# A change to a kernel

A Trainium2 kernel in raw Bass. Each change is traced through the code before it is run; then its result is given, and at the end why.

## The inputs

From the reference program:

~~~python
kernel_name = 'mk_flamingo_gated_d4_seqx_r4_754fd3'
~~~

The reference program's inputs, by name, type and shape:

~~~text
x: float32 [2, 1024, 256]
ctx_1024: float32 [2, 77, 256]
fside_BxSxS2_0: float32 [2, 1024, 77]
mask_Bx1xSxS2_ff0: float32 [2, 1, 1024, 77]
mask_Bx1x1xS2_ff0: float32 [2, 1, 1, 77]
mask_Bx1xSxS2_ik1: int32 [2, 1, 1024, 77]
g_xattn: float32 [4]
g_ffn: float32 [4]
L0_xattn_wq: float32 [256, 16, 64]
L0_xattn_wk: float32 [256, 16, 64]
L0_xattn_wv: float32 [256, 16, 64]
L0_xattn_wo: float32 [16, 64, 256]
L0_ffn_qweights: int32 [6, 256, 256]
L0_ffn_scales: float32 [6, 256, 16]
L0_ffn_biases: float32 [6, 256]
L0_ffn_lora_a: float32 [6, 32, 256]
L0_ffn_lora_b: float32 [6, 256, 32]
L0_ffn_ln_gamma: float32 [3, 256]
L0_ffn_ln_beta: float32 [3, 256]
L1_xattn_Wq: float32 [4, 256, 16, 64]
L1_xattn_Wk: float32 [4, 256, 16, 64]
L1_xattn_Wv: float32 [4, 256, 16, 64]
L1_xattn_Wo: float32 [4, 16, 64, 256]
L1_xattn_Wth: float32 [4, 1, 32]
L1_xattn_bth: float32 [4, 32]
L1_xattn_Wto: float32 [4, 32, 1]
L1_xattn_bto: float32 [4, 1]
L1_xattn_Wf1: float32 [4, 256, 1024]
L1_xattn_bf1: float32 [4, 1024]
L1_xattn_Wf2: float32 [4, 1024, 256]
L1_xattn_bf2: float32 [4, 256]
L1_ffn_gate_w: float32 [8, 256]
L1_ffn_gate_b: float32 [8]
L1_ffn_rms_w: float32 [8]
L1_ffn_w1: float32 [8, 256, 512]
L1_ffn_b1: float32 [8, 512]
L1_ffn_w2: float32 [8, 512, 256]
L1_ffn_b2: float32 [8, 256]
L2_xattn_Wv: float32 [16, 16]
L2_xattn_Wk: float32 [16, 16]
L2_xattn_Wq: float32 [16, 16]
L2_xattn_Wo: float32 [256, 256]
L2_xattn_bo: float32 [256]
L2_ffn_gate_w: float32 [256, 8]
L2_ffn_sh_gate: float32 [256, 512]
L2_ffn_sh_up: float32 [256, 512]
L2_ffn_sh_down: float32 [512, 256]
L2_ffn_rt_gate: float32 [8, 256, 512]
L2_ffn_rt_up: float32 [8, 256, 512]
L2_ffn_rt_down: float32 [8, 512, 256]
L3_xattn_Wq: float32 [256, 256]
L3_xattn_bq: float32 [256]
L3_xattn_Wk: float32 [256, 256]
L3_xattn_bk: float32 [256]
L3_xattn_Wv: float32 [256, 256]
L3_xattn_bv: float32 [256]
L3_xattn_Wo: float32 [256, 256]
L3_xattn_bo: float32 [256]
L3_ffn_g1: float32 [256]
L3_ffn_g2: float32 [256]
L3_ffn_w_down: float32 [256, 128]
L3_ffn_wq: float32 [128, 128]
L3_ffn_wk: float32 [128, 128]
L3_ffn_wv: float32 [128, 128]
L3_ffn_w_up: float32 [128, 256]
L3_ffn_router_w: float32 [256, 8]
L3_ffn_w1: float32 [8, 256, 512]
L3_ffn_w2: float32 [8, 512, 256]
L3_ffn_w3: float32 [8, 256, 512]
~~~

## The kernel

This version passes the check below. Parts that the changes do not touch are left out, as marked.

~~~python
from contextlib import ExitStack
import numpy as np
import concourse.bass as bass
from concourse import mybir
from concourse.alu_op_type import AluOpType as ALU
F32 = mybir.dt.float32
I32 = mybir.dt.int32
BF16 = mybir.dt.bfloat16
ACT = mybir.ActivationFunctionType
AX = mybir.AxisListType
P = 128
B, S, D = 2, 1024, 256
KD = D // P
TB = S // P
NT = B * TB
H, S2 = 16, 77
HK = H * S2
CH = -(-HK // P)
LASTROWS = HK - (CH - 1) * P
HE = H * 64
NTE = HE // P
PAIR = 2 * S2
VPAD = P + PAIR
CTX = B * S2
E, F = 8, 512
FC = F // P
GRP = 512
TG = GRP // P
NG = NT // TG
NEG = -1.0e30
BANK = 512
HD3 = 8
STOP = None
class Queue:
    def __init__(self, eng, sem, step=1):
        self.eng, self.sem, self.step, self.count, self.seen = eng, sem, step, 0, {}
    def wait(self, *marks):
        for mark in marks:
            if mark is None:
                continue
            queue, value = mark
            if self.seen.get(id(queue), 0) < value:
                self.eng.wait_ge(queue.sem, value)
                self.seen[id(queue)] = value
    def mark(self, ins):
        ins.then_inc(self.sem, self.step)
        self.count += self.step
        return (self, self.count)
    def last(self):
        return (self, self.count) if self.count else None
    def __call__(self, build, *after):
        self.wait(self.last(), *after)
        return self.mark(build(self.eng))
class Lane(Queue):
    def __init__(self, sem):
        super().__init__(None, sem, 16)
def program(nc, a, out):
    with ExitStack() as ctx:
        build(nc, ctx, a, out)
def build(nc, ctx, a, out):
    def sb(name, shape, dt=F32):
        return ctx.enter_context(nc.sbuf_tensor(name, shape, dt))
    def sem(name):
        return ctx.enter_context(nc.semaphore(name))
    def scratch(name, shape, dt=F32):
        return nc.dram_tensor(name, shape, dt, kind="Internal").ap()
    PE = Queue(nc.tensor, sem("pe_done"))
    V = Queue(nc.vector, sem("vector_done"))
    A = Queue(nc.scalar, sem("scalar_done"))
    G = Queue(nc.gpsimd, sem("gpsimd_done"))
    SP = Queue(nc.sync, sem("sync_unused"))
    dma_lanes = [Lane(sem(f"dma_{n}_landed")) for n in "abcdefghij"]
    dma_a, dma_b, dma_c, dma_d, dma_e, dma_f, *more_lanes = dma_lanes
    lanes = [PE, V, A, G, *dma_lanes]
    def load(lane, dst, src, *after, columns=False):
        SP.wait(*after)
        return lane.mark(SP.eng.dma_start(dst, src, allow_slow_non_contiguous=columns))
    ahead = dma_f
    def fence(spare=None):
        for lane in dma_lanes:
            if lane is not spare:
                SP.wait(lane.last())
        for q in (PE, V, A, G):
            q.wait(q.last())
        nc.all_engine_barrier()
        for q in lanes:
            if q.count and q is not spare:
                nc.vector.sem_clear(q.sem)
        nc.all_engine_barrier()
        for q in lanes:
            if q is not spare:
                q.count = 0
        for q in (PE, V, A, G, SP):
            q.seen = {}
    x = sb("x", [P, NT, D])
    inner = sb("inner", [P, NT, D])
    Kt = sb("Kt", [P, B, KD, HK])
    Vt = sb("Vt", [P, B, CH, D])
    weights = sb("weights", [P, 4 * 2048])
    expert_w = sb("expert_w", [P, 2 * 3072])
    prep = sb("prep", [P, 2048 + NTE * B * PAIR + B * (NTE * VPAD + P)])
    shared = sb("shared", [P, 2 * HK + 2 * CH * P])
    prob = shared[:, 0:2 * HK].rearrange("p (n c) -> p n c", n=2)
    probT = shared[:, 2 * HK:].rearrange("p (n c m) -> p n c m", n=2, c=CH)
    xnT = shared[:, 0:KD * NT * P].rearrange("p (k n) -> p k n", k=KD)
    bias = sb("bias", [P, NT, S2])
    ctxT = sb("ctxT", [P, KD, CTX])
    ident = sb("ident", [P, P])
    block = sb("block", [P, 8])
    ones = sb("ones", [P, P])
    small = sb("small", [P, 880])
    bn6 = sb("bn6", [P, NT, 6])
    meanvar = sb("meanvar", [P, NT, 2])
    rstd = sb("rstd", [P, NT])
    gates = sb("gates", [P, NT, E])
    tanh_g = sb("tanh_g", [P, 8])
    xn = sb("xn", [P, 2, D])
    xnTt = sb("xnTt", [P, 2, KD, P])
    qTt = sb("qTt", [P, 2, KD, P])
    row = sb("row", [P, 2, 64])
    psum = ctx.enter_context(nc.psum_tensor("psum", [P, 8, BANK], F32))
    flat = psum[:, :, :].rearrange("p b c -> p (b c)")
    sT = inner[:, :, :].rearrange("p t d -> p (t d)").rearrange("p (k n) -> p k n", k=KD)
    def bcast(src, n):
        return src.rearrange("(o n) -> o n", o=1).to_broadcast([P, n])
    fside = sb("fside", [P, NT, S2])
    for bt in range(B):
        load(dma_a, x[:, bt * TB:(bt + 1) * TB, :], a["x"][bt].rearrange("(t p) d -> p t d", p=P))
    graw = small[:, 0:8]
    load(dma_b, graw[:, 0:4], bcast(a["g_xattn"], 4))
    load(dma_b, graw[:, 4:8], bcast(a["g_ffn"], 4))
    ctx_rows = prep[:, 0:2 * D].rearrange("p (k d) -> p k d", k=2)
    ctx_flat = a["ctx_1024"].rearrange("b s d -> (b s) d")
    load(dma_b, ctx_rows[:, 0, :], ctx_flat[0:P])
# ... lines 135 to 151 left out
    collected = set()
    def collect(src, tile):
        return V(lambda e: e.bn_stats(bn6[:, tile, :], src[:, tile, :]))
    def statistics(src, inside=None, outside=None):
        if id(src) not in collected:
            for t in range(NT):
                collect(src, t)
        V.wait(V.last())
        for t in range(NT):
            V.mark(nc.vector.bn_aggr(meanvar[:, t, :], bn6[:, t, :]))
        reciprocal_root(meanvar[:, :, 1], inside, outside)
    def reciprocal_root(var, inside, outside):
        V(lambda e: e.tensor_scalar(rstd[:, :], var, inside or 0.0, None, ALU.add))
        r = A(lambda e: e.activation(rstd[:, :], rstd[:, :], ACT.Sqrt), V.last())
        V.wait(r)
        if outside:
            V(lambda e: e.tensor_scalar(rstd[:, :], rstd[:, :], outside, None, ALU.add))
        V(lambda e: e.reciprocal(rstd[:, :], rstd[:, :]))
    def normalise(dst, src, t, *after):
        return V(lambda e: e.tensor_scalar(dst, src[:, t, :], meanvar[:, t, 0:1], rstd[:, bass.ds(t, 1)],
                                           ALU.subtract, ALU.mult), *after)
    def turn(src, dst_psum, *after):
        PE.wait(*after)
        for k in range(KD):
            ins = nc.tensor.transpose(dst_psum[:, k * P:(k + 1) * P], src[:, k * P:(k + 1) * P],
                                      ident[:, :])
        return PE.mark(ins)
    class Ring:
        def __init__(self, banks):
            self.banks, self.free, self.n = banks, [None] * len(banks), -1
        def take(self):
            self.n = (self.n + 1) % len(self.banks)
            return self.banks[self.n], self.free[self.n]
        def give(self, mark):
            self.free[self.n] = mark
    WqT = prep[:, 0:2048].rearrange("p (t d) -> p t d", t=NTE)
# ... lines 188 to 190 left out
    def clear_expanded():
        half = prep.shape[1] // 2
        G(lambda e: e.memset(prep[:, 0:half], 0.0))
        V(lambda e: e.memset(prep[:, half:], 0.0))
        fence()
    def fetch_wide(lane, wq, wk, wv, wo):
        for n, w in enumerate((wq, wk, wv)):
            load(lane, weights[:, n * 2048:(n + 1) * 2048].rearrange("p (k n) -> p k n", k=KD), w)
        return load(lane, weights[:, 6144:8192].rearrange("p (t d) -> p t d", t=NTE), wo)
    def prepare_wide(landed=None):
# ... lines 201 to 204 left out
        ring = Ring(list(range(8)))
        for w, scale, dst in ((Wk, 0.125, lambda t, i: kexp[64 * i:64 * i + 64, t, :, S2 * i:S2 * i + S2]),
                                      (Wv, 1.0, lambda t, i: vexp[64 * i:64 * i + 64, :, t * VPAD + P + S2 * i:t * VPAD + P + S2 * i + S2])):
# ... lines 208 to 229 left out
        for t in range(NTE):
            for k in range(KD):
                bank, free = ring.take()
                PE.wait(turned, kv_done, free)
                m = PE.mark(nc.tensor.matmul(psum[:, bank, 0:B * PAIR], WqT[:, t, k * P:(k + 1) * P],
                                             kexp[:, t, :, :].rearrange("p b c -> p (b c)"), start=True, stop=True))
# ... lines 236 to 254 left out
        ring = Ring([4, 5, 6, 7])
# ... lines 256 to 284 left out
    WIDE = [[(n * BANK, min(BANK, HK - n * BANK), [(0, n * BANK), (1, n * BANK)])] for n in range(3)]
    HALF = 8 * S2
    NARROW = [[(0, BANK, [(0, 0)])],
              [(BANK, HALF - BANK, [(0, BANK)]), (HALF, 2 * BANK - HALF, [(1, 0)])],
              [(2 * BANK, HK - 2 * BANK, [(1, 2 * BANK - HALF)])]]
    def attention(stream, pieces, scale, biased, gate, project=None):
        with nc.Fori(0, B) as bt:
# ... lines 292 to 298 left out
            def normal(t):
                return normalise(xn[:, t % 2, :], stream, bt * TB + t, xn_read[t % 2])
            def turn_tile(t, n):
                par = t % 2
                so = flat[:, (6 + par) * BANK:(6 + par) * BANK + D]
                tr = turn(xn[:, par, :], so, n, xt_read[par], free_o[par])
                xn_read[par] = tr
                return tr
            def keep_tile(t, tr):
                par = t % 2
                so = flat[:, (6 + par) * BANK:(6 + par) * BANK + D]
                cp = A(lambda e: e.copy(xnTt[:, par, :, :].rearrange("p k c -> p (k c)"), so), tr, lhs_read[par])
                xt_read[par] = cp
                return cp
            def queries(t, cp):
                par = t % 2
                if project is not None:
                    cp = project(par, flat[:, (6 + par) * BANK:(6 + par) * BANK + D], cp)
                    xt_read[par] = cp
                return cp
# ... lines 319 to 345 left out
            def share(t, ex):
                par = t % 2
                Pb = prob[:, par, :].rearrange("p (h c) -> p h c", h=H)
                total = row[:, par, H:2 * H]
                V(lambda e: e.tensor_reduce(total, Pb, AX.X, ALU.add), ex)
                V(lambda e: e.reciprocal(total, total))
                return V(lambda e: e.tensor_tensor(Pb, Pb, total.unsqueeze(2).to_broadcast([P, H, S2]), ALU.mult))
            def turn_probabilities(t, ready):
                par = t % 2
                base = par * 3 * BANK
                PE.wait(ready)
                marks = []
                for b0 in range(0, CH, 4):
# ... lines 359 to 386 left out
            def residual(t, m):
                o = flat[:, (6 + t % 2) * BANK + D:(6 + t % 2) * BANK + 2 * D]
                tile = bt * TB + t
                free_o[t % 2] = V(lambda e: e.scalar_tensor_tensor(stream[:, tile, :], o, gate, stream[:, tile, :],
                                                                   ALU.mult, ALU.add), m)
                collect(stream, tile)
# ... lines 393 to 411 left out
    def slot(s):
        w = expert_w[:, s * 3072:(s + 1) * 3072]
        return (w[:, 0:1024].rearrange("p (k f) -> p k f", k=KD), w[:, 1024:2048].rearrange("p (k f) -> p k f", k=KD),
                w[:, 2048:3072].rearrange("p (f d) -> p f d", f=FC))
    bias1 = sb("bias1", [P, 2, FC])
    hidden = prep[:, 0:4 * GRP].rearrange("p (n c) -> p n c", n=4)
    gated_tmp = prep[:, 4 * GRP:6 * GRP].rearrange("p (n c) -> p n c", n=2)
    def fresh_state():
        return {"ring": Ring([0, 1, 2, 3]), "hid": [None] * 4, "y": [None, None], "n": 0, "tmp": [None, None]}
    def experts(acc, slots, func, gated, xT, gate_of, state=None, last=None, feed=None, between=None):
        state = state or fresh_state()
        hring = state["ring"]
        def first(s, landed, g, f):
            w1, w3, _ = slot(s)
            n = state["n"]
            state["n"] += 1
            outs = []
            for w in ((w1, w3) if gated else (w1,)):
                bank, free = hring.take()
                i = hring.n
                PE.wait(free, landed)
                for k in range(KD):
                    ins = nc.tensor.matmul(psum[:, bank, :], w[:, k, f * P:(f + 1) * P],
                                           xT(s)[:, k, g * GRP:(g + 1) * GRP], start=(k == 0), stop=(k == KD - 1))
                outs.append((bank, i, PE.mark(ins)))
            h = hidden[:, n % 4, :]
            if gated:
                (b0, i0, m0), (b1, i1, m1) = outs
                tm = gated_tmp[:, n % 2, :]
                r = A(lambda e: e.activation(tm, psum[:, b0, :], func), m0, state["tmp"][n % 2])
                hring.free[i0] = r
                r = V(lambda e: e.tensor_tensor(h, psum[:, b1, :], tm, ALU.mult), m1, r, state["hid"][n % 4])
                hring.free[i1] = r
                state["tmp"][n % 2] = r
            else:
                b0, i0, m0 = outs[0]
                r = A(lambda e: e.activation(h, psum[:, b0, :], func, bias=bias1[:, s, f:f + 1]),
                      m0, state["hid"][n % 4], landed)
                hring.free[i0] = r
            return n, r
        def second(s, g, f, n, ready):
            _, _, w2 = slot(s)
            y = flat[:, (4 + 2 * (g % 2)) * BANK:(6 + 2 * (g % 2)) * BANK]
            PE.wait(ready, state["y"][g % 2] if f == 0 else None)
            for t in range(TG):
                ins = nc.tensor.matmul(y[:, t * D:(t + 1) * D], hidden[:, n % 4, t * P:(t + 1) * P], w2[:, f, :],
                                       start=(f == 0 and t % 2 == 0), stop=(f == FC - 1), skip_group_check=True)
            m = PE.mark(ins)
            state["hid"][n % 4] = m
            if f == FC - 1:
                for t in range(TG):
                    tile = g * TG + t
                    state["y"][g % 2] = V(lambda e: e.scalar_tensor_tensor(
                        acc[:, tile, :], y[:, t * D:(t + 1) * D], gate_of(s, tile), acc[:, tile, :],
                        ALU.mult, ALU.add), m)
                    if s == last:
                        collect(acc, tile)
        behind = None
# ... lines 470 to 482 left out
        second(*behind)
    def fetch_expert(lane, s, w1, w3, w2, b1, *after):
        to1, to3, to2 = slot(s)
        load(lane, to1, w1.rearrange("(k p) f -> p k f", p=P), *after)
        if w3 is not None:
            load(lane, to3, w3.rearrange("(k p) f -> p k f", p=P))
        if b1 is not None:
            load(lane, bias1[:, s, :], b1.rearrange("(f p) -> p f", p=P), columns=True)
        return load(lane, to2, w2.rearrange("(f p) d -> p f d", p=P))
    def expert_pairs(acc, fetch, func, gated, xT, gate_of):
        with nc.Fori(0, E // 2) as i:
            state = fresh_state()
            got1 = fetch(dma_b, 1, 2 * i + 1)
            experts(acc, [(0, None)], func, gated, xT, lambda s, tile: gate_of(2 * i, tile), state)
            fetch(dma_a, 0, (2 * i + 2) % E, PE.last(), A.last())
            experts(acc, [(1, got1)], func, gated, xT, lambda s, tile: gate_of(2 * i + 1, tile), state, last=1)
            fence(spare=ahead)
        collected.add(id(acc))
    def feed_input(src, dst, per_tile=None, gain=None):
        with nc.Fori(0, B) as bt:
            xn_read = [None, None]
            read = [None, None]
            for t in range(TB):
                par = t % 2
                tile = bt * TB + t
                bank = flat[:, par * BANK:(par + 1) * BANK]
                n = normalise(xn[:, par, :], src, tile, xn_read[par])
                tr = turn(xn[:, par, :], bank[:, 0:D], n, read[par])
                xn_read[par] = tr
                A.wait(tr)
                if gain is None:
                    read[par] = A(lambda e: e.copy(dst[:, :, bass.ds(tile * P, P)],
                                                   bank[:, 0:D].rearrange("p (k c) -> p k c", k=KD)))
                else:
                    for k in range(KD):
                        read[par] = A(lambda e: e.mul(dst[:, k, bass.ds(tile * P, P)], bank[:, k * P:(k + 1) * P],
                                                      gain[:, k:k + 1]))
                if per_tile:
                    read[par] = per_tile(tile, par, bank, read[par])
            fence(spare=ahead)
    logits = sb("logits", [P, NT, E])
    wide = small[:, 0:4 * NT * E].rearrange("p (n t e) -> p n t e", n=4, e=E)
    w_gate = small[:, 4 * NT * E:4 * NT * E + KD * E].rearrange("p (k e) -> p k e", k=KD)
    b_gate = small[0:1, 4 * NT * E + KD * E:4 * NT * E + KD * E + E]
    def router(with_bias, gain=None):
        def work(tile, par, bank, after):
            A.wait(after)
            if gain is None:
                A(lambda e: e.copy(xnTt[:, par, :, :].rearrange("p k c -> p (k c)"), bank[:, 0:D]))
            else:
                for k in range(KD):
                    A(lambda e: e.mul(xnTt[:, par, k, :], bank[:, k * P:(k + 1) * P], gain[:, k:k + 1]))
            PE.wait(A.last())
            o = bank[:, D:D + E]
            if with_bias:
                nc.tensor.matmul(o, ones[0:1, :], b_gate, start=True, stop=False)
            for k in range(KD):
                ins = nc.tensor.matmul(o, xnTt[:, par, k, :], w_gate[:, k, :], start=(k == 0 and not with_bias),
                                       stop=(k == KD - 1))
            return A(lambda e: e.copy(logits[:, tile, :], o), PE.mark(ins))
        return work
    def over(v):
        return v.unsqueeze(2).to_broadcast([P, NT, E])
    def first_best(best, scores_, top, order):
        V(lambda e: e.tensor_reduce(top, scores_, AX.X, ALU.max))
        V(lambda e: e.tensor_tensor(best, scores_, over(top), ALU.is_equal))
        V(lambda e: e.tensor_tensor(best, best, order.unsqueeze(1).to_broadcast([P, NT, E]), ALU.mult))
        V(lambda e: e.tensor_reduce(rank[:, :], best, AX.X, ALU.max))
        V(lambda e: e.tensor_tensor(best, best, over(rank[:, :]), ALU.is_equal))
    rank = sb("rank", [P, NT])
    top_a = sb("top_a", [P, NT])
    top_b = sb("top_b", [P, NT])
    order = sb("order", [P, E])
    def descending():
        for e_ in range(E):
            G(lambda e: e.memset(order[:, e_:e_ + 1], float(E - e_)))
    def finish():
        o = None
        for bt in range(B):
            o = load(dma_a, out[bt].rearrange("(t p) d -> p t d", p=P), x[:, bt * TB:(bt + 1) * TB, :])
        SP.wait(o)
    def head64(ap):
        return ap.rearrange("(k p) n h -> p k (n h)", p=P)
    def begins(stage):
        return STOP is None or (STOP[1] < stage <= STOP[0])
    if begins(0):
        load(dma_c, bias[:, :, :], a["mask_Bx1xSxS2_ff0"][:, 0].rearrange("b (t p) s -> p (b t) s", p=P))
        fetch_wide(dma_d, head64(a["L0_xattn_wq"]), head64(a["L0_xattn_wk"]), head64(a["L0_xattn_wv"]),
                   a["L0_xattn_wo"].rearrange("n h d -> (n h) d").rearrange("(t p) d -> p t d", p=P))
        clear_expanded()
        prepare_wide()
        statistics(x, 1e-5)
        fence()
        attention(x, WIDE, 1.0, True, tanh_g[:, 0:1])
    def quantised_ffn():
        NL, R = 6, 32
        WT = expert_w[:, 0:NL * 2 * D].rearrange("p (j k o) -> p j k o", j=NL, k=KD)
        q = expert_w[:, NL * 2 * D:2 * NL * 2 * D].bitcast(I32).rearrange("p (j h d) -> p j h d", j=NL, h=2)
        z = prep[:, 0:NT * D].rearrange("p (t d) -> p t d", t=NT)
        rest = prep[:, NT * D:]
        sc = rest[:, 0:192].rearrange("p (j h g) -> p j h g", j=NL, h=2)
        lb = rest[:, 192:576].rearrange("p (j h r) -> p j h r", j=NL, h=2)
# ... lines 585 to 593 left out
        load(dma_b, la, a["L0_ffn_lora_a"].rearrange("j r d -> r j d"))
        load(dma_b, brow, a["L0_ffn_biases"].rearrange("(o j) d -> o j d", o=1).to_broadcast([P, NL, D]))
        for blk in range(3):
            load(dma_b, gamma[:, blk, :], a["L0_ffn_ln_gamma"][blk].rearrange("(k p) -> p k", p=P), columns=True)
            l_s = load(dma_b, beta[:, blk, :], a["L0_ffn_ln_beta"][blk].rearrange("(k p) -> p k", p=P), columns=True)
        statistics(x, 1e-5)
        for t in range(NT):
            normalise(inner[:, t, :], x, t)
        ring = Ring([0, 1, 2, 3, 4, 5, 6, 7])
        V.wait(l_q, l_s)
        PE.wait(l_s)
        lb_read, wf_read = [None, None], [None, None]
        for n in range(2 * NL):
            j, h, i = n // 2, n % 2, n % 2
            bank, free = ring.take()
            PE.wait(free)
            m = PE.mark(nc.tensor.transpose(psum[0:R, bank, 0:P], lb[:, j, h, :], ident[:, :]))
# ... lines 611 to 678 left out
    def decoder():
        K = 32
# ... lines 681 to 688 left out
            def __init__(self, layer):
                def vector_of(name, n):
                    return a[name][layer].rearrange("(o n) -> o n", o=1).to_broadcast([P, n])
                load(dma_e, wth, a["L1_xattn_Wth"][layer].to_broadcast([P, K]))
                load(dma_e, bth, vector_of("L1_xattn_bth", K))
                load(dma_e, wto, a["L1_xattn_Wto"][layer].rearrange("k o -> o k").to_broadcast([P, K]), columns=True)
                self.got = load(dma_e, bto[:, 0:1], vector_of("L1_xattn_bto", 1), columns=True)
                self.j, self.used = -1, [None, None]
# ... lines 697 to 762 left out
    def one_gate_experts():
        gw = small[0:E, 600:600 + D]
        b2 = small[0:E, 600:600 + D]
        def fetch(lane, s, e, *after):
            return fetch_expert(lane, s, a["L1_ffn_w1"][e], None, a["L1_ffn_w2"][e], a["L1_ffn_b1"][e], *after)
        fetch(ahead, 0, 0)
# ... lines 769 to 798 left out
        for t in range(NT):
            V(lambda e: e.scalar_tensor_tensor(x[:, t, :], psum[:, 0, 0:D], gates[:, t, 0:1], x[:, t, :],
                                               ALU.mult, ALU.add), m)
        fence()
        expert_pairs(x, fetch, ACT.Gelu, False, lambda s: xnT, lambda e, tile: gates[:, tile, 0:1])
    rms_w = sb("rms_w", [P, E])
    if begins(3):
        one_gate_experts()
    def block_diagonal(dst, lhs, rhs, bank, landed):
        PE.wait(landed)
        m = PE.mark(nc.tensor.matmul(psum[:, bank, 0:P], lhs, rhs, start=True, stop=True))
        b3 = block[:, :].unsqueeze(2).to_broadcast([P, 8, 16])
        V(lambda e: e.tensor_tensor(dst.rearrange("p (h c) -> p h c", h=8),
                                    psum[:, bank, 0:P].rearrange("p (h c) -> p h c", h=8), b3, ALU.mult), m)
    def shared_head_attention():
        rep = weights[0:16, 0:3 * P].rearrange("p (n h c) -> p n h c", n=3, h=8)
        raw = weights[0:16, 3 * P:3 * P + 48].rearrange("p (n c) -> p n c", n=3)
        bd = weights[:, 512:512 + 2 * P].rearrange("p (n c) -> p n c", n=2)
        wo_rows = weights[:, 1024:1024 + KD * D].rearrange("p (k d) -> p k d", k=KD)
        woT = weights[:, 2048:2048 + KD * D].rearrange("p (k d) -> p k d", k=KD)
        bo = weights[:, 3072:3072 + D]
        mask_i = prep[:, 7000:7000 + NT * S2].bitcast(I32).rearrange("p (t s) -> p t s", t=NT)
        for n, name in enumerate(("Wk", "Wq", "Wv")):
            got = load(dma_a, raw[:, n, :], a["L2_xattn_" + name])
        load(dma_b, wo_rows, a["L2_xattn_Wo"].rearrange("(k p) d -> p k d", p=P))
        got_o = load(dma_b, bo, bcast(a["L2_xattn_bo"], D))
        got_m = load(dma_c, mask_i, a["mask_Bx1xSxS2_ik1"][:, 0].rearrange("b (t p) s -> p (b t) s", p=P))
        statistics(x, 1e-5)
        V(lambda e: e.tensor_scalar(bias[:, :, :], mask_i, 0.0, -1e20, ALU.is_equal, ALU.mult), got_m)
        for n in range(3):
            V(lambda e: e.tensor_copy(rep[:, n, :, :], raw[:, n, :].unsqueeze(1).to_broadcast([16, 8, 16])), got)
        wide_rep = rep[:, :, :, :].rearrange("p n h c -> p n (h c)")
        block_diagonal(bd[:, 0, :], wide_rep[:, 0, :], wide_rep[:, 1, :], 0, V.last())
        eye = weights[0:16, 3400:3400 + P].rearrange("p (h c) -> p h c", h=8)
        V(lambda e: e.tensor_copy(eye, ident[0:16, 0:16].unsqueeze(1).to_broadcast([16, 8, 16])))
        block_diagonal(bd[:, 1, :], wide_rep[:, 2, :], eye.rearrange("p h c -> p (h c)"), 1, V.last())
        for k in range(KD):
            PE.wait(got_o)
            for o in range(KD):
                ins = nc.tensor.transpose(psum[:, 2 + k, o * P:(o + 1) * P], wo_rows[:, o, k * P:(k + 1) * P], ident[:, :])
            turned_ = V(lambda e: e.tensor_copy(woT[:, k, :], psum[:, 2 + k, 0:D]), PE.mark(ins))
        def projection(n):
            def of(dst, g):
                PE.wait(V.last())
                return PE.mark(nc.tensor.matmul(dst, bd[:, n, :], ctxT[:, g, :], start=True, stop=True))
            return of
        prepare_narrow(projection(0), projection(1), woT, turned_, None, bo)
        fence()
        attention(x, NARROW, 1.0 / 16.0, True, tanh_g[:, 2:3])
    if begins(4):
        shared_head_attention()
    def best_expert():
        def fetch(lane, s, e, *after):
            return fetch_expert(lane, s, a["L2_ffn_rt_gate"][e], a["L2_ffn_rt_up"][e], a["L2_ffn_rt_down"][e], None, *after)
        fetch(ahead, 0, 0)
        fetch_expert(ahead, 1, a["L2_ffn_sh_gate"], a["L2_ffn_sh_up"], a["L2_ffn_sh_down"], None)
        descending()
        load(dma_b, w_gate, a["L2_ffn_gate_w"].rearrange("(k p) e -> p k e", p=P))
        statistics(x, 1e-5)
        fence()
        feed_input(x, xnT, router(False))
        best = wide[:, 0]
        first_best(best, logits[:, :, :], top_a[:, :], order[:, :])
        V(lambda e: e.tensor_scalar(gates[:, :, :], best, tanh_g[:, 6:7], None, ALU.mult))
        A(lambda e: e.activation(top_a[:, :], top_a[:, :], ACT.Exp, scale=-1.0), V.last())
        V(lambda e: e.tensor_scalar(top_a[:, :], top_a[:, :], 1.0, None, ALU.add), A.last())
        V(lambda e: e.reciprocal(top_a[:, :], top_a[:, :]))
        V(lambda e: e.tensor_tensor(rstd[:, :], rstd[:, :], top_a[:, :], ALU.mult))
        fence()
        feed_input(x, sT)
        experts(x, [(1, None)], ACT.Silu, True, lambda s: xnT, lambda s, tile: tanh_g[:, 6:7])
        fence()
        expert_pairs(x, fetch, ACT.Silu, True, lambda s: sT, lambda e, tile: gates[:, tile, bass.ds(e, 1)])
    if begins(5):
        best_expert()
    def biased_attention():
        w = [weights[:, n * KD * D:(n + 1) * KD * D].rearrange("p (k d) -> p k d", k=KD) for n in range(4)]
        kv_bias = weights[:, 2400:2404]
        bq = weights[:, 2404:2406]
        bo = weights[:, 2410:2410 + D]
        for n, name in enumerate(("Wq", "Wk", "Wv", "Wo")):
            got = load(dma_a, w[n], a["L3_xattn_" + name].rearrange("(k p) d -> p k d", p=P))
        for g in range(KD):
            for n, name in enumerate(("bk", "bv")):
                load(dma_b, kv_bias[:, 2 * g + n:2 * g + n + 1],
                     a["L3_xattn_" + name][g * P:(g + 1) * P].rearrange("(p o) -> p o", o=1), columns=True)
            load(dma_b, bq[:, g:g + 1], a["L3_xattn_bq"][g * P:(g + 1) * P].rearrange("(p o) -> p o", o=1), columns=True)
        got_b = load(dma_b, bo, bcast(a["L3_xattn_bo"], D))
        statistics(x, 1e-5)
        V.wait(got_b, got)
        def projection(n):
            def of(dst, g):
                PE.wait(got)
                for k in range(KD):
                    ins = nc.tensor.matmul(dst, w[n][:, k, g * P:(g + 1) * P], ctxT[:, k, :], start=(k == 0), stop=(k == KD - 1))
                return PE.mark(ins)
            return of
        prepare_narrow(projection(1), projection(2), w[3], got, kv_bias, bo)
        fence()
        q_read = [None, None]
        def project(par, so, after):
            PE.wait(after)
            for g in range(KD):
                for k in range(KD):
                    ins = nc.tensor.matmul(so[:, g * P:(g + 1) * P], w[0][:, k, g * P:(g + 1) * P], xnTt[:, par, k, :],
                                           start=(k == 0), stop=(k == KD - 1))
            m = PE.mark(ins)
            for g in range(KD):
                r = A(lambda e: e.activation(qTt[:, par, g, :], so[:, g * P:(g + 1) * P], ACT.Identity,
                                             bias=bq[:, g:g + 1]), m)
            return r
        attention(x, NARROW, 0.25, False, tanh_g[:, 3:4], project=project)
    if begins(6):
        biased_attention()
    def latent_block():
        L = H * HD3
        EPS = 1e-5
        PARTS = 3
        STACK = PARTS * PARTS * HD3
        ROWS = STACK + PARTS
        SLOTS, TURN = 4, H
        q_dram = scratch("q_heads", (B * H, PARTS, HD3, S), BF16)
        qk_parts = scratch("qk_parts", (2, PARTS, B * H, HD3, S), BF16)
        k_dram = scratch("k_heads", (B * H, PARTS, PARTS, HD3, S), BF16)
# ... lines 923 to 925 left out
        PT_COLS = sum(S - j * P for j in range(TB))
# ... lines 927 to 941 left out
        gain = small_w[:, 256:260].rearrange("p (n k) -> p n k", n=2)
# ... lines 943 to 969 left out
        def mean_square_statistics():
            statistics(inner, EPS)
            sq = top_a[:, :]
            V(lambda e: e.tensor_tensor(sq, meanvar[:, :, 0], meanvar[:, :, 0], ALU.mult))
            V(lambda e: e.tensor_tensor(meanvar[:, :, 1], meanvar[:, :, 1], sq, ALU.add))
            reciprocal_root(meanvar[:, :, 1], EPS, None)
            V(lambda e: e.memset(meanvar[:, :, 0], 0.0))
# ... lines 977 to 983 left out
        feed_input(inner, xnT, gain=gain[:, 0, :])
# ... lines 985 to 1018 left out
        fence()
        def fetch_head(slot_, index, *after):
            lane = more_lanes[slot_]
            load(lane, heads[0:STACK, 1, slot_, :], k_dram[index].rearrange("a b c s -> (a b c) s"), *after)
            for a_ in range(PARTS):
                got_ = load(lane, heads[a_ * PARTS * HD3:(a_ + 1) * PARTS * HD3, 0, slot_, :],
                            q_dram[index].rearrange("b c s -> (b c) s"))
            return got_
# ... lines 1027 to 1030 left out
        with nc.Fori(0, B * H // TURN) as i:
# ... lines 1032 to 1051 left out
            def maxima_rows(h):
# ... lines 1053 to 1058 left out
                ring.give(r)
                A.wait(rows.get(h - 2))
                for a_ in range(PARTS):
                    r = A(lambda e: e.copy(mparts[:, h % 2, a_, :], left), V.last())
# ... lines 1063 to 1095 left out
            def keep_sums(h, m):
                p_ = h % 2
                sums_read[0] = A(lambda e: e.copy(sums[:, p_, :], flat[0:9, 6 * BANK:8 * BANK]), m, sums_read[1])
# ... lines 1099 to 1113 left out
            def take_values(h):
                vals[h % 2] = G(lambda e: e.tensor_copy(
                    head_values[:, h % 2, :, :],
                    values.rearrange("p (b t) h c -> p b t h c", b=B)[:, i // (H // TURN), :, (i * TURN + h) % H, :]),
                    values_read[h % 2])
# ... lines 1119 to 1123 left out
            for h in range(TURN + 1):
                if h < TURN:
                    nxt = fetch_head((h + 3) % SLOTS, (i * TURN + h + 3) % (B * H), PE.last())
                    if h + 3 < TURN:
                        landed[h + 3] = nxt
                    take_values(h)
                for j in range(TB):
# ... lines 1131 to 1134 left out
                    if h >= 1:
                        m = weigh(h - 1, (j,), done_exp[h - 1])
                    if j == 0 and 2 <= h + 1 < TURN:
                        rows[h + 1] = maxima_rows(h + 1)
                    if j == 3 and h >= 2:
                        divide(h - 2)
                if h < TURN:
                    done_exp[h] = A.last()
                if h >= 1:
                    exp_read[(h - 1) % 2] = values_read[(h - 1) % 2] = m
                    keep_sums(h - 1, m)
            divide(TURN - 1)
            fence()
        oT_read, free = [None, None], [None, None]
        for t in range(NT):
            par = t % 2
            bank = psum[:, par, :]
            PE.wait(free[par])
            tr = PE.mark(nc.tensor.transpose(bank[:, 0:P], attended[:, t, :], ident[:, :]))
            cp = A(lambda e: e.copy(xnTt[:, par, 0, :], bank[:, 0:P]), tr, oT_read[par])
            PE.wait(cp)
            m = PE.mark(nc.tensor.matmul(bank[:, D:2 * D], xnTt[:, par, 0, :], w_up, start=True, stop=True))
            oT_read[par] = m
            free[par] = V(lambda e: e.tensor_tensor(inner[:, t, :], bank[:, D:2 * D], inner[:, t, :], ALU.add), m)
            collect(inner, t)
        mean_square_statistics()
        gain2 = small[:, 600:602]
        V(lambda e: e.tensor_copy(gain2, gain[:, 1, :]))
        fence()
        def fetch(lane, s, e, *after):
            return fetch_expert(lane, s, a["L3_ffn_w1"][e], a["L3_ffn_w3"][e], a["L3_ffn_w2"][e], None, *after)
        fetch(ahead, 0, 0)
        feed_input(inner, xnT, router(False, gain2), gain=gain2)
        p, first_, second_, left = (wide[:, n] for n in range(4))
        V(lambda e: e.tensor_reduce(top_a[:, :], logits[:, :, :], AX.X, ALU.max))
        V(lambda e: e.tensor_tensor(p, logits[:, :, :], over(top_a[:, :]), ALU.subtract))
        A(lambda e: e.activation(p, p, ACT.Exp), V.last())
        V.wait(A.last())
        first_best(first_, p, top_a[:, :], order[:, :])
        V(lambda e: e.scalar_tensor_tensor(left, first_, -2.0, p, ALU.mult, ALU.add))
        first_best(second_, left, top_b[:, :], order[:, :])
        V(lambda e: e.tensor_tensor(first_, first_, second_, ALU.add))
        V(lambda e: e.tensor_tensor(top_a[:, :], top_a[:, :], top_b[:, :], ALU.add))
        V(lambda e: e.reciprocal(top_a[:, :], top_a[:, :]))
        V(lambda e: e.tensor_tensor(p, p, over(top_a[:, :]), ALU.mult))
        V(lambda e: e.tensor_tensor(p, p, first_, ALU.mult))
        V(lambda e: e.tensor_scalar(gates[:, :, :], p, tanh_g[:, 7:8], None, ALU.mult))
        for t in range(NT):
            V(lambda e: e.scalar_tensor_tensor(x[:, t, :], inner[:, t, :], tanh_g[:, 7:8], x[:, t, :], ALU.mult, ALU.add))
        fence()
        expert_pairs(x, fetch, ACT.Silu, True, lambda s: xnT, lambda e, tile: gates[:, tile, bass.ds(e, 1)])
    if begins(7):
        latent_block()
    finish()
_TYPES = {"f": F32, "i": I32}
def rotation_tables():
    freq = np.float32(1.0) / np.float32(10000.0) ** (np.arange(0, HD3, 2, dtype=np.float32) / np.float32(HD3))
    angle = freq[:, None] * np.arange(S, dtype=np.float32)[None, :]
    rows = np.tile(np.repeat(angle, 2, axis=0), (H, 1))
    return np.cos(rows).astype(np.float32), np.sin(rows).astype(np.float32)
def kernel(**inputs):
    import concourse.bacc as bacc
    from concourse.bass_utils import run_bass_kernel_spmd
    nc = bacc.Bacc("TRN2", target_bir_lowering=False, num_devices=1)
    arrays, aps = {}, {}
    for name, value in inputs.items():
        v = np.ascontiguousarray(value)
        arrays["in_" + name] = v
        aps[name] = nc.dram_tensor("in_" + name, v.shape, _TYPES[v.dtype.kind], kind="ExternalInput").ap()
    for name, table in zip(("rope_cos", "rope_sin"), rotation_tables()):
        arrays["in_" + name] = table
        aps[name] = nc.dram_tensor("in_" + name, table.shape, F32, kind="ExternalInput").ap()
    out = nc.dram_tensor("out_0", (B, S, D), F32, kind="ExternalOutput").ap()
    program(nc, aps, out)
    r = run_bass_kernel_spmd(nc, [arrays], core_ids=[0])
    return r.results[0]["out_0"]
~~~

## The check

Each version is built for the chip and then run in the instruction-level simulator with its race detector on. The run must end, and the outputs must be finite and agree with the reference within bounds. A version can fail by a data race, a semaphore race, a deadlock, NaN or inf, wrong values, a read of memory that it has not written, or a refusal by the build. The simulator fills memory that was never written with NaN and refuses most reads of bytes that still belong to an earlier tile.

## Change 1, to the kernel above

~~~diff
--- before.py
+++ after.py
@@ -24,6 +24,7 @@
 CTX = B * S2
 E, F = 8, 512
 FC = F // P
+CHUNK = 256
 GRP = 512
 TG = GRP // P
 NG = NT // TG
@@ -71,6 +72,8 @@
     SP = Queue(nc.sync, sem("sync_unused"))
     dma_lanes = [Lane(sem(f"dma_{n}_landed")) for n in "abcdefghij"]
     dma_a, dma_b, dma_c, dma_d, dma_e, dma_f, *more_lanes = dma_lanes
+    gather_lanes = [Lane(sem(f"gather_{n}_landed")) for n in "abcdefgh"]
+    dma_lanes += gather_lanes
     lanes = [PE, V, A, G, *dma_lanes]
     def load(lane, dst, src, *after, columns=False):
         SP.wait(*after)
@@ -82,6 +85,10 @@
                 SP.wait(lane.last())
         for q in (PE, V, A, G):
             q.wait(q.last())
+        if any(lane.count for lane in gather_lanes):
+            for lane in gather_lanes:
+                G.wait(lane.last())
+            nc.gpsimd.dma_reset(range(gather_lanes[0].sem.num, gather_lanes[-1].sem.num + 1))
         nc.all_engine_barrier()
         for q in lanes:
             if q.count and q is not spare:
@@ -556,6 +563,188 @@
     def descending():
         for e_ in range(E):
             G(lambda e: e.memset(order[:, e_:e_ + 1], float(E - e_)))
+    SROW = prep[:, 4096:]
+    def routed(K, turns, per_turn, x_rows, y_rows, w1, w3, w2, chosen, gain, gate_of, rows_of, meanwhile):
+        total = turns * per_turn
+        assert total >= K * NT * P // CHUNK + E - 1 and per_turn % 3 == 0
+        flat3 = lambda n, at: SROW[:, at:at + n]
+        te = lambda at: SROW[:, at:at + NT * E].rearrange("p (t e) -> p t e", e=E)
+        both, place, before, tile_count = te(0), te(128), te(256), te(384)
+        per_expert, chunks, first_row, last_chunk = (flat3(E, 512 + E * n) for n in range(4))
+        ramp, partition = flat3(8, 544), flat3(1, 552)
+        steps = SROW[:, 560:560 + E * 8].rearrange("p (e c) -> p e c", c=8)
+        numbers, expert_of = flat3(total, 640), flat3(total, 672)
+        passed = SROW[:, 704:704 + total * (E - 1)].rearrange("p (c e) -> p c e", e=E - 1)
+        where = flat3(K * NT, 900).rearrange("p (k t) -> p k t", k=K)
+        where_i = flat3(K * NT, 940).bitcast(I32).rearrange("p (k t) -> p k t", k=K)
+        w_row = flat3(total, 980).bitcast(I32)
+        w_row_now = flat3(3, 1010).bitcast(I32)
+        earlier = qTt[:, 0, 0, :]
+        G(lambda e: e.affine_select(out=earlier, in_=ones[:, :], compare_op=ALU.is_ge, fill=0.0, base=-1,
+                                    pattern=[[1, P]], channel_multiplier=-1))
+        if K == 1:
+            both = chosen[0]
+        else:
+            V(lambda e: e.tensor_tensor(both, chosen[0], chosen[1], ALU.add))
+        both_flat = both.rearrange("p t e -> p (t e)")
+        PE.wait(V.last(), G.last())
+        nc.tensor.matmul(psum[:, 0, 0:NT * E], earlier, both_flat, start=True, stop=True)
+        nc.tensor.matmul(psum[:, 0, NT * E:2 * NT * E], ones[:, :], both_flat, start=True, stop=True)
+        m = PE.mark(nc.tensor.matmul(psum[:, 0, 2 * NT * E:2 * NT * E + 1], earlier, ones[:, 0:1], start=True, stop=True))
+        counts = psum[:, 0, :].rearrange("p (n t e) -> p n t e", n=4, e=E)
+        V(lambda e: e.tensor_copy(place, counts[:, 0]), m)
+        V(lambda e: e.tensor_copy(tile_count, counts[:, 1]))
+        V(lambda e: e.tensor_copy(partition, psum[:, 0, 2 * NT * E:2 * NT * E + 1]))
+        PE.wait(V.last())
+        V(lambda e: e.memset(before[:, 0, :], 0.0))
+        for t in range(1, NT):
+            V(lambda e: e.tensor_tensor(before[:, t, :], before[:, t - 1, :], tile_count[:, t - 1, :], ALU.add))
+        V(lambda e: e.tensor_tensor(per_expert, before[:, NT - 1, :], tile_count[:, NT - 1, :], ALU.add))
+        V(lambda e: e.tensor_scalar(ramp, order[:, :], -float(CHUNK), float(E * CHUNK), ALU.mult, ALU.add))
+        V(lambda e: e.tensor_tensor(steps, per_expert.unsqueeze(2).to_broadcast([P, E, 8]),
+                                    ramp.unsqueeze(1).to_broadcast([P, E, 8]), ALU.is_gt))
+        V(lambda e: e.tensor_reduce(chunks, steps, AX.X, ALU.add))
+        V(lambda e: e.tensor_copy(last_chunk[:, 0:1], chunks[:, 0:1]))
+        for e_ in range(1, E):
+            V(lambda e: e.tensor_tensor(last_chunk[:, e_:e_ + 1], last_chunk[:, e_ - 1:e_], chunks[:, e_:e_ + 1], ALU.add))
+        V(lambda e: e.tensor_tensor(first_row, last_chunk, chunks, ALU.subtract))
+        V(lambda e: e.tensor_scalar(first_row, first_row, float(CHUNK), None, ALU.mult))
+        V(lambda e: e.tensor_tensor(place, place, before, ALU.add))
+        V(lambda e: e.tensor_tensor(place, place, first_row.unsqueeze(1).to_broadcast([P, NT, E]), ALU.add))
+        for k in range(K):
+            V(lambda e: e.tensor_tensor(before, place, chosen[k], ALU.mult))
+            V(lambda e: e.tensor_reduce(where[:, k, :], before, AX.X, ALU.add))
+        V(lambda e: e.tensor_copy(where_i, where))
+        for c in range(0, total, 8):
+            n = min(8, total - c)
+            V(lambda e: e.tensor_scalar(numbers[:, c:c + n], order[:, 0:n], -1.0, float(E + c), ALU.mult, ALU.add))
+        V(lambda e: e.tensor_tensor(passed, numbers.unsqueeze(2).to_broadcast([P, total, E - 1]),
+                                    last_chunk[:, 0:E - 1].unsqueeze(1).to_broadcast([P, total, E - 1]), ALU.is_ge))
+        V(lambda e: e.tensor_reduce(expert_of, passed, AX.X, ALU.add))
+        V(lambda e: e.tensor_scalar(expert_of, expert_of, float(P), None, ALU.mult))
+        V(lambda e: e.tensor_tensor(expert_of, expert_of, partition.to_broadcast([P, total]), ALU.add))
+        V(lambda e: e.tensor_copy(w_row, expert_of))
+        by_row = (w1.rearrange("e (p k) f -> (e p) (k f)", k=KD), w3.rearrange("e (p k) f -> (e p) (k f)", k=KD),
+                  w2.rearrange("e (p j) d -> (e p) (j d)", j=FC))
+        slots = (expert_w[:, 0:3072], weights[:, 0:3072], expert_w[:, 3072:6144])
+        flat_inner = inner[:, :, :].rearrange("p t d -> p (t d)")
+        rows_in = flat_inner[:, 0:3 * 512].rearrange("p (s n d) -> p s n d", s=3, n=2)
+        xT = flat_inner[:, 1536:1536 + 1024].rearrange("p (s k c) -> p s k c", s=2, k=KD)
+        y_out = flat_inner[:, 2560:2560 + 1024].rearrange("p (s n d) -> p s n d", s=2, n=2)
+        x_chunk = x_rows.rearrange("(c n p) d -> c p n d", n=2, p=P)
+        y_chunk = y_rows.rearrange("(c n p) d -> c p n d", n=2, p=P)
+        def fetch_weights(s, chunk, *after):
+            G(lambda e: e.tensor_copy(w_row_now[:, s:s + 1], w_row[:, bass.ds(chunk, 1)]), *after)
+            G.wait(G.last())
+            for n in range(3):
+                got_ = gather_lanes[s].mark(nc.gpsimd.indirect_dma_start(
+                    slots[s][:, n * 1024:(n + 1) * 1024], None, by_row[n],
+                    bass.IndirectOffsetOnAxis(w_row_now[:, s:s + 1], 0)))
+            return got_
+        def fetch_rows(s, chunk, *after):
+            return load((dma_a, dma_b, dma_c)[s], rows_in[:, s, :, :], x_chunk[chunk], *after)
+        G.wait(V.last())
+        for t in range(NT):
+            G.wait(rows_of(t))
+            for k in range(K):
+                sent = gather_lanes[3].mark(nc.gpsimd.indirect_dma_start(
+                    x_rows, bass.IndirectOffsetOnAxis(where_i[:, k, t:t + 1], 0), inner[:, t, :], None))
+        for s in range(2):
+            fetch_weights(s, s)
+        meanwhile()
+        for s in range(2):
+            fetch_rows(s, s, sent)
+        fence()
+        with nc.Fori(0, turns) as i:
+            ring = Ring([0, 1, 2, 3])
+            hid_read = [None] * 4
+            state = {"n": 0}
+            turned, landed_w, landed_x = {}, {0: None, 1: None}, {0: None, 1: None}
+            rows_read, slot_read, xT_read, xT_bank = {}, {}, {}, {}
+            y_free, y_stored = {}, {}
+            def turn_rows(c):
+                s, par = c % 3, c % 2
+                bank = psum[:, 6 + par, :]
+                PE.wait(landed_x[c], xT_bank.get(c - 2))
+                for k in range(KD):
+                    for n in range(2):
+                        ins = nc.tensor.transpose(bank[:, (2 * k + n) * P:(2 * k + n + 1) * P],
+                                                  rows_in[:, s, n, k::KD], ident[:, :])
+                rows_read[c] = PE.mark(ins)
+                for k in range(KD):
+                    r_ = A(lambda e: e.mul(xT[:, par, k, :], bank[:, 2 * k * P:2 * (k + 1) * P],
+                                           gain[:, k:k + 1] if gain is not None else 1.0), rows_read[c], xT_read.get(c - 2))
+                turned[c] = xT_bank[c] = r_
+            def first(c, j):
+                s, par = c % 3, c % 2
+                bank, free = ring.take()
+                PE.wait(free, landed_w[c], turned[c])
+                for n in range(2):
+                    w = slots[s][:, n * 1024:(n + 1) * 1024].rearrange("p (k f) -> p k f", k=KD)
+                    for k in range(KD):
+                        ins = nc.tensor.matmul(psum[:, bank, n * CHUNK:(n + 1) * CHUNK], w[:, k, j::FC], xT[:, par, k, :],
+                                               start=(k == 0), stop=(k == KD - 1))
+                m = xT_read[c] = PE.mark(ins)
+                n = state["n"]
+                state["n"] += 1
+                h, tm = hidden[:, n % 4, 0:CHUNK], gated_tmp[:, n % 2, 0:CHUNK]
+                r_ = A(lambda e: e.activation(tm, psum[:, bank, 0:CHUNK], ACT.Silu), m, hid_read[(n - 2) % 4])
+                r_ = V(lambda e: e.tensor_tensor(h, psum[:, bank, CHUNK:2 * CHUNK], tm, ALU.mult), r_, hid_read[n % 4])
+                ring.give(r_)
+                return c, j, n, r_
+            def second(c, j, n, ready):
+                s, par = c % 3, c % 2
+                w = slots[s][:, 2048:3072].rearrange("p (j d) -> p j d", j=FC)
+                PE.wait(ready, y_free.get(c - 2))
+                for t in range(2):
+                    ins = nc.tensor.matmul(psum[:, 4 + par, t * D:(t + 1) * D], hidden[:, n % 4, t * P:(t + 1) * P],
+                                           w[:, j, :], start=(j == 0 and t == 0), stop=(j == FC - 1), skip_group_check=True)
+                m = hid_read[n % 4] = PE.mark(ins)
+                if j == FC - 1:
+                    slot_read[c] = m
+                    y_free[c] = V(lambda e: e.tensor_copy(y_out[:, par, :, :].rearrange("p n d -> p (n d)"),
+                                                          psum[:, 4 + par, :]), m, y_stored.get(c - 2))
+                    y_stored[c] = load((dma_d, dma_e)[par], y_chunk[i * per_turn + c], y_out[:, par, :, :], y_free[c])
+            turn_rows(0)
+            behind = None
+            for c in range(per_turn):
+                for j in range(FC):
+                    now = first(c, j)
+                    if behind is not None:
+                        second(*behind)
+                    behind = now
+                    if j == 0:
+                        nxt = (i * per_turn + c + 2) % total
+                        w_, x_ = fetch_weights((c + 2) % 3, nxt, slot_read.get(c - 1)), \
+                            fetch_rows((c + 2) % 3, nxt, rows_read.get(c - 1))
+                        if c + 2 < per_turn:
+                            landed_w[c + 2], landed_x[c + 2] = w_, x_
+                    if j == 2 and c + 1 < per_turn:
+                        turn_rows(c + 1)
+            second(*behind)
+            fence()
+        back = (inner, shared[:, 0:NT * D].rearrange("p (t d) -> p t d", t=NT))
+        arrived = {}
+        for q in range(0, NT, 4):
+            for k in range(K):
+                lane = gather_lanes[K * (q // 4) + k]
+                for t in range(q, q + 4):
+                    arrived[k, q] = lane.mark(nc.gpsimd.indirect_dma_start(
+                        back[k][:, t, :], None, y_rows, bass.IndirectOffsetOnAxis(where_i[:, k, t:t + 1], 0)))
+        for t in range(NT):
+            for k in range(K):
+                V(lambda e: e.scalar_tensor_tensor(x[:, t, :], back[k][:, t, :], gate_of(k, t), x[:, t, :],
+                                                   ALU.mult, ALU.add), arrived[k, t // 4 * 4])
+            collect(x, t)
+        collected.add(id(x))
+        fence()
+    def clear_rows(dst):
+        zeros = qTt[:, :, :, :].rearrange("p n k c -> p (n k c)")
+        V(lambda e: e.memset(zeros, 0.0))
+        view = dst.rearrange("(n p) d -> p n d", p=P)
+        n = view.shape[1]
+        for at in range(0, n, 2):
+            load(ahead, view[:, at:at + 2, :], zeros.rearrange("p (n d) -> p n d", n=2), V.last())
     def finish():
         o = None
         for bt in range(B):
@@ -848,27 +1037,24 @@
     if begins(4):
         shared_head_attention()
     def best_expert():
-        def fetch(lane, s, e, *after):
-            return fetch_expert(lane, s, a["L2_ffn_rt_gate"][e], a["L2_ffn_rt_up"][e], a["L2_ffn_rt_down"][e], None, *after)
-        fetch(ahead, 0, 0)
+        x_rows, y_rows = (scratch(n, (15 * CHUNK, D)) for n in ("L2_sorted", "L2_results"))
         fetch_expert(ahead, 1, a["L2_ffn_sh_gate"], a["L2_ffn_sh_up"], a["L2_ffn_sh_down"], None)
         descending()
         load(dma_b, w_gate, a["L2_ffn_gate_w"].rearrange("(k p) e -> p k e", p=P))
+        clear_rows(x_rows)
         statistics(x, 1e-5)
-        fence()
+        fence(spare=ahead)
         feed_input(x, xnT, router(False))
         best = wide[:, 0]
         first_best(best, logits[:, :, :], top_a[:, :], order[:, :])
-        V(lambda e: e.tensor_scalar(gates[:, :, :], best, tanh_g[:, 6:7], None, ALU.mult))
         A(lambda e: e.activation(top_a[:, :], top_a[:, :], ACT.Exp, scale=-1.0), V.last())
         V(lambda e: e.tensor_scalar(top_a[:, :], top_a[:, :], 1.0, None, ALU.add), A.last())
         V(lambda e: e.reciprocal(top_a[:, :], top_a[:, :]))
         V(lambda e: e.tensor_tensor(rstd[:, :], rstd[:, :], top_a[:, :], ALU.mult))
         fence()
-        feed_input(x, sT)
-        experts(x, [(1, None)], ACT.Silu, True, lambda s: xnT, lambda s, tile: tanh_g[:, 6:7])
-        fence()
-        expert_pairs(x, fetch, ACT.Silu, True, lambda s: sT, lambda e, tile: gates[:, tile, bass.ds(e, 1)])
+        routed(1, 5, 3, x_rows, y_rows, a["L2_ffn_rt_gate"], a["L2_ffn_rt_up"], a["L2_ffn_rt_down"], [best], None,
+               lambda k, t: tanh_g[:, 6:7], lambda t: normalise(inner[:, t, :], x, t),
+               lambda: experts(x, [(1, None)], ACT.Silu, True, lambda s: xnT, lambda s, tile: tanh_g[:, 6:7]))
     if begins(5):
         best_expert()
     def biased_attention():
@@ -1161,9 +1347,11 @@
         gain2 = small[:, 600:602]
         V(lambda e: e.tensor_copy(gain2, gain[:, 1, :]))
         fence()
-        def fetch(lane, s, e, *after):
-            return fetch_expert(lane, s, a["L3_ffn_w1"][e], a["L3_ffn_w3"][e], a["L3_ffn_w2"][e], None, *after)
-        fetch(ahead, 0, 0)
+        x_rows, y_rows = (scratch(n, (24 * CHUNK, D)) for n in ("L3_sorted", "L3_results"))
+        clear_rows(x_rows)
+        row_gain = small[:, 604:606]
+        load(dma_e, row_gain, a["L3_ffn_g2"].rearrange("(p k) -> p k", k=KD))
+        fence(spare=ahead)
         feed_input(inner, xnT, router(False, gain2), gain=gain2)
         p, first_, second_, left = (wide[:, n] for n in range(4))
         V(lambda e: e.tensor_reduce(top_a[:, :], logits[:, :, :], AX.X, ALU.max))
@@ -1173,16 +1361,16 @@
         first_best(first_, p, top_a[:, :], order[:, :])
         V(lambda e: e.scalar_tensor_tensor(left, first_, -2.0, p, ALU.mult, ALU.add))
         first_best(second_, left, top_b[:, :], order[:, :])
-        V(lambda e: e.tensor_tensor(first_, first_, second_, ALU.add))
-        V(lambda e: e.tensor_tensor(top_a[:, :], top_a[:, :], top_b[:, :], ALU.add))
-        V(lambda e: e.reciprocal(top_a[:, :], top_a[:, :]))
-        V(lambda e: e.tensor_tensor(p, p, over(top_a[:, :]), ALU.mult))
-        V(lambda e: e.tensor_tensor(p, p, first_, ALU.mult))
-        V(lambda e: e.tensor_scalar(gates[:, :, :], p, tanh_g[:, 7:8], None, ALU.mult))
+        V(lambda e: e.tensor_tensor(rank[:, :], top_a[:, :], top_b[:, :], ALU.add))
+        V(lambda e: e.reciprocal(rank[:, :], rank[:, :]))
+        for k, top in enumerate((top_a, top_b)):
+            V(lambda e: e.tensor_tensor(gates[:, :, k], top[:, :], rank[:, :], ALU.mult))
+            V(lambda e: e.tensor_scalar(gates[:, :, k], gates[:, :, k], tanh_g[:, 7:8], None, ALU.mult))
         for t in range(NT):
             V(lambda e: e.scalar_tensor_tensor(x[:, t, :], inner[:, t, :], tanh_g[:, 7:8], x[:, t, :], ALU.mult, ALU.add))
         fence()
-        expert_pairs(x, fetch, ACT.Silu, True, lambda s: xnT, lambda e, tile: gates[:, tile, bass.ds(e, 1)])
+        routed(2, 4, 6, x_rows, y_rows, a["L3_ffn_w1"], a["L3_ffn_w3"], a["L3_ffn_w2"], [first_, second_], row_gain,
+               lambda k, t: gates[:, t, k:k + 1], lambda t: normalise(inner[:, t, :], inner, t), lambda: None)
     if begins(7):
         latent_block()
     finish()
~~~

### Trace

1. The diff by hunk.
 - `CHUNK = 256`.
 - Eight `gather_lanes`, appended to `dma_lanes` after `*more_lanes` is unpacked; `lanes` includes them.
 - `fence`: if a gather lane has a count, G waits for all of them, then `dma_reset` over their semaphore range, before the first barrier.
 - `routed` and `clear_rows`: tables in `prep[:, 4096:]`, rows in `inner`, weights in `expert_w` and `weights`, PSUM banks 0-7, two DRAM scratches.
 - `best_expert`: dense pairs replaced by `routed(1, 5, 3, ...)`, with the shared expert as `meanwhile`.
 - `latent_block`: dense pairs replaced by `routed(2, 4, 6, ...)`; gates by rank k.

2. Sizes. K=1: 16·128/256 + 7 = 15 and total = 15. K=2: 16 + 7 = 23 and total = 24; 3 and 6 divide by 3. Scratches have 15·256 and 24·256 rows. `prep` has 2048 + 8·2·154 + 2·(8·282 + 128) = 2048 + 2464 + 4768 = 9280 columns, so SROW has 5184. Tables at K=2: numbers 640-664, expert_of 672-696, passed 704 + 24·7 = 872, where 900-932, where_i 940-972, w_row 980-1004, w_row_now 1010-1013. Nothing overlaps. `hidden` and `gated_tmp` end at 6·512 = 3072, below 4096. `steps` is 560-624. SBUF growth is none, as no `sb` is added.

3. Could `steps` with 8 columns undercount? An expert can have at most 2048 tokens at K=1 and also at K=2, since two choices differ; 2048/256 = 8. `ramp` = order·(-256) + 2048 with order = 8..1 gives 0, 256, ..., 1792; counts > ramp summed is the ceiling. Right.

4. `earlier`: value = -1 - p + c ≥ 0, so 1 where c > p; as lhsT, out[m] = sum over p < m. That is the exclusive prefix. `partition` = number of p < m = m. The three matmuls write columns 0-127, 128-255, 256 of bank 0, each `start=True`; none accumulates afterwards, so clearing the bits harms nothing. `counts` reshapes 512 into 4·16·8. `qTt[:, 0, 0, :]` last held zeros of `clear_rows`, read by DMAs on `ahead`. Are those reads done before `affine_select` writes? In `best_expert`, `fence(spare=ahead)` and the fence in `feed_input` spare `ahead`, but the plain `fence()` before `routed` makes SP wait for `ahead`. In `latent_block` the plain `fence()` after the residual loop does the same. Closed.

5. `clear_rows` memset of `qTt` by V follows fences; in `best_expert` it follows `fetch_expert` and `descending` after attention, whose unseen tail cannot be judged. Does `feed_input` touch `qTt`? It uses `xn`, `bank`, `xnTt`; no. The zero rows land in `x_rows` on `ahead`, waited on at the plain fence before the scatter. `view` has 30 or 48 tiles; pairs fit. Count of `ahead`: K=2, 24·16 = 384, plus earlier marks; spared fences keep the count. Inside `Fori` in `feed_input` no lane waits on `ahead`.

6. Loads on `ahead` before: `fetch_expert(ahead, 1, ...)` into slot 1, then cleared by the plain `fence()` before `routed`, so `(1, None)` reads landed weights. But slot 1 is `expert_w[:, 3072:6144]`, and `slots` are expert_w 0:3072, weights 0:3072, expert_w 3072:6144. Before `meanwhile`, `fetch_weights(0, 0)` and `(1, 1)` fill the first two only. Third slot is first filled inside the loop, after `fence()`. Good. Does `weights` still matter? Attention of layer 2 is finished; the L3 attention loads come after `routed`'s final fence. In `latent_block` `w_up` is used before the fence; `small_w` and others are partly unseen, but the attended stage is over.

7. `w_row_now[:, s:s+1]` is per s. `fetch_weights` copies on G, waits, then issues three gathers with [P,1] indices. May the rewrite race with a DMA still reading the offsets? Slot s is rewritten for chunk c+2 having been used for chunk c-1; the G wait is `slot_read.get(c - 1)`, a PE mark after PE waited on `landed_w[c-1]` or, where that is None, after the fence. For c=0 at loop start the fence closes it. For c = per_turn-1, slot (c+2)%3 held c-1; same. Across turns: chunk c+2 ≥ per_turn goes to slot (c+2)%3; per_turn%3 == 0 so next turn's chunk 0 is slot 0 and 1 is slot 1. Closed by the assertion and the fence. `w_row[:, bass.ds(chunk, 1)]` with chunk `(i·3 + c + 2) % 15` on Pool is a register expression, like `(2 * i + 2) % E` before.

8. Data: `by_row` rows p·k: `"e (p k) f -> (e p) (k f)"` gives row e·128+p containing D rows 2p and 2p+1. So w[p, k] is D index 2p+k; `rows_in[:, s, n, k::KD]` transposed gives d = 2p+k. Match. `row_gain` "(p k) -> p k" agrees. w2: F index 4p+j; `w[:, k, j::FC]` yields hidden f = 4m+j on partition m. Match. `expert_of` for chunks past all is at most 7: passed sums 7 comparisons. Padding rows are zeros, finite.
   The w1 view is a DRAM AP with dim-0 stride 2·512 and e stride 256·512: 128·1024 = 131072 merges. w2: 128·1024 = 512·256. Good.

9. Scatter: `normalise(inner[:, t, :], x, t)` on V, using rstd multiplied by 1/top for L2. Original: `feed_input(x, sT)` used that rstd. Yes. Does `inner` alias `sT`? sT is no longer used. `xnT` is in `shared`, read by `meanwhile`. `sent` is the last mark of lane 3; waited by SP through `fetch_rows`. Destination indices are unique; all 16 on one lane, and the wait is for the last total. L2: 16·16 = 256; L3: 32·16 = 512. Sixteen gathers in flight share one semaphore, but the total is the whole sum, which needs every increment. `fetch_rows` writes `rows_in` = inner columns 0:1536, tiles 0-5, sources of the scatters: ordered by `sent`.
   In L3, `normalise(inner[:, t, :], inner, t)` is in place; residual reads of inner precede by the fence. `meanvar[:, :, 0]` is zero and rstd from mean square, kept. `feed_input` does not change them; `first_best` uses rank, not rstd.

10. Gates: L3 top_a is overwritten by `first_best(first_, p, top_a)`, the max p = 1; top_b the second. In `left` = p - 2·first, the best is at most -1. Weight k = top/(a+b). `gates[:, :, k]` strided, legal. `best` masks stay in `wide`, `small` 0:512; `row_gain` at 604:606 beyond gain2 600:602; w_gate is 512:528. OK. `dma_e` load of row_gain is fenced. For K=2 `V` ops serialise.

11. L2 meanwhile: `experts` uses banks 0-3 for hring and 4-7 for y; bank 0 was read by V before: `PE.wait(V.last())` after the copies closes it. `hidden` is in prep 0:2048. Scatters read `inner` while experts writes x; `normalise` reads x on V earlier than acc writes, same queue with waits. `collect` is not called there (last=None). V marks are chained by `Queue.__call__`.

12. Loop body hazards. `first` for n: A writes tm with `hid_read[(n - 2) % 4]`: PE read of hidden n-2 implies V of n-2 had read tm. At n ≥ 2: iteration n's first is issued before second(n-1), but second(n-2) is done by then; `hid_read[(n-2)%4]` is set. h waits `hid_read[n%4]` from n-4. Good. Is `xT_read.get(c-2)` in turn_rows: set by last `first`. `turn_rows(c+1)` waits landed_x[c+1], bank par of c-1, released by `xT_bank`. y bank 4+par: y_free(c-2). Start only at (j=0, t=0): the t=1 half finds cleared bits and overwrites. `first`: two groups in one bank; n=0 is finished before n=1 begins, whose start clears bits harmlessly. `y_out` store waits y_stored(c-2). `PE.wait(ready, y_free)`: None is skipped. `first` with landed_w[0] None: fenced.
   rows_in slot (c+2)%3 held c-1: `rows_read.get(c-1)` set by turn_rows(c-1). OK. At c=0, chunk 2 slot 2: free by the fence.
   A's `e.mul` with 1.0 immediate or a [P,1] pointer is used before in the code. `xT[:, par, k, :]` is 256 columns, the bank slice 2k·128 to 2(k+1)·128. Fine.

13. Semaphores in `Fori`: the waits in the `routed` loop have constant values, so here each trip must start with the semaphores they use at zero. Before the loop, `fence()` zeroes counts and clears. In the loop, gather lanes 0-2 have counts, so the fence waits and resets on G, clears by V between barriers. The spare is None. `fence` waits: SP over all `dma_lanes`, G on gather lanes. `dma_reset` follows G's waits but the clear happens after the barrier by vector; other lanes' semaphores in the range are at zero or finished. The range needs contiguous numbers; eight consecutive `semaphore` entries are allocated together. What `dma_reset` demands of SWDGE semaphores the Trainium skill does not say; it is issued when all the gather lanes' DMAs have landed and just before the barrier. After it, V's `sem_clear` on already reset semaphores comes after the barrier. `feed_input` fences with `spare=ahead` inside a Fori run before gathers, so counts are zero there; in L3 they were cleared at the end of L2's routed fence.

14. Final gather: `back[1]` = `shared[:, 0:4096]`; shared has 2·1232 + 2·10·128 = 2464 + 2560 = 5024. Fits. xnT there was last read by L3's router feed only (never experts), fenced. Gather into `inner` follows the fence, so y stores landed. Lanes K·(q/4)+k run 0-7 for K=2, 0-3 for K=1; each lane carries four DMAs, waited at the last total of 64. V waits `arrived[k, t//4*4]`. where_i intact in prep. Nothing between reads of `y_rows` and its next use. Every gathered row lies in chunks below total, all stored.

15. Builder legality: `"o"`-less forms `partition.to_broadcast([P, total])` from [P,1]; `where` cast fp32 to int32 by tensor_copy, exact integers. `affine_select` on Pool over SBUF only. `tensor_scalar(numbers[:, c:c+n], ...)` with n=7 at K=1's tail: 8+7 = 15. `order` is filled by `descending`, called in `best_expert` and again in `latent_block`, and `order` has its own buffer. `by_row` gathers have 2-D offsets. When K=1, `both = chosen[0]` is `wide[:, 0]`, whose `"p t e -> p (t e)"` merge is contiguous. `e.tensor_tensor(place, place, before)` reads all of `before`, row 0 set by memset. STOP is None, so L2 runs first.

16. Could V read `tile_count` for the PE's partial state? V waits m, the last matmul; matmuls complete in program order. G's `G.wait(V.last())` covers where_i and w_row before the scatter and copies. The residual loop's `e.tensor_copy(w_row_now...)` on Pool reads only its own partition's data.
    `statistics` after routed uses `collected`: id(x) has been collected by attention already, and bn6 refreshed per tile. Final x of L3 collects unused.

17. Weighing: no fault found. The riskiest access is the refill of weight slot (c+2)%3 and its index column while chunk c-1 may be using them; `fetch_weights((c + 2) % 3, nxt, slot_read.get(c - 1))` orders it. The left-out attention and prepare lines and the Pool reset are residual risk. A pass is forecast.

Verdict before the run: it passes the check (chance of passing: 77 in 100).

### Result

The version passed the check.

## Why change 1 passed

A near version failed with a data race:

~~~text
PsumBankConflict: PSUM bank conflict (core 0): DVE READ(psum) and the earlier PE WRITE(psum) both use PSUM bank 0, partitions 0-31, and nothing orders them: the earlier instruction is PE instruction #5430 and engine DVE is only synchronized with PE instructions through #5428.
Prior Instruction I-8497 :  PE Matmult out=[dt.float32@psum_set:[[4096, 128], [1, 512]]] in=[dt.float32@shared_set+2048:[[5024, 128], [1, 512]], dt.float32@expert_w_set+3584:[[6144, 128], [1, 128]]] start_tensor_calc=False stop_tensor_calc=True tile_size=(128, 128) tile_position=(0, 0)  update:S[pe_done]++1
[cut]
~~~

From that version to this one:

~~~diff
--- before.py
+++ after.py
@@ -596,4 +596,5 @@
         V(lambda e: e.tensor_copy(tile_count, counts[:, 1]))
         V(lambda e: e.tensor_copy(partition, psum[:, 0, 2 * NT * E:2 * NT * E + 1]))
+        PE.wait(V.last())
         V(lambda e: e.memset(before[:, 0, :], 0.0))
         for t in range(1, NT):
~~~

The easiest place to break is PSUM bank 0 between the count matmuls and the shared expert. `routed` writes counts into `psum[:, 0, ...]`, and three vector copies read them out. `meanwhile()` then runs `experts` with a fresh `Ring([0, 1, 2, 3])`. Its first bank is 0, its `free` is `None`, and slot 1 comes with `landed` `None`, so `PE.wait(free, landed)` waits for nothing.

`PE.wait(V.last())`, placed after the `partition` copy, makes the tensor queue wait for the last of those reads.

The near version lacks only that line. Its message names a PE write of 512 columns in bank 0, from `shared_set+2048` and `expert_w_set+3584`. These are `xnT` at k = 1 (1·2048) and slot 1's `w1` at k = 1, f = 0 (3072 + 512): the shared expert's first group. Vector is synchronised through PE #5428, likely the third count matmul whose mark `m` the first copy waits on; #5430 is two later. The printed part of the message does not name the vector instruction, which is likely one of the three copies.

The deciding rule is in the message and agrees with the Trainium skill's PSUM page: two engines on one bank and quadrant must be ordered, because accesses that overlap there raise `PSUM_COLLISION` on the chip. The near version on a chip: not run.

The trace in hindsight. The forecast was right. Step 11 decided it: `PE.wait(V.last())` after the copies closes bank 0. Step 17 ranked the weight-slot refill as riskiest instead.

False steps, and one that the print does not show:
- Step 9, "rstd multiplied by 1/top": the factor is 1/(1 + exp(-top)). "Sixteen gathers in flight" are scatters.
- Step 5, "plus earlier marks" for K = 2: the plain `fence()` just before `clear_rows` in `latent_block` leaves `ahead` at zero, so the count is 384 alone.
- Step 12, `e.mul` with 1.0 "used before in the code": true of the whole kernel (`prepare_wide`, for `Wv`), but the `e.mul` lines printed before the change show only the pointer form.
- Step 14, "last read by L3's router feed only": that feed writes `xnT`; the router multiplies `xnTt`.
- Step 16, "The residual loop's" copy of `w_row_now` stands in `fetch_weights`.

Step 13 assumed contiguous semaphore numbers and left the reset's demands open; the pass settles these for the simulator only. Steps 5 and 6 touched left-out attention and latent lines.

To carry over. When a new PSUM use is followed by a callback that builds a fresh bank ring with empty `free` marks, check that the tensor queue waits for the last vector read of those banks before the ring's first matmul.
